# A change to a kernel

A Trainium2 kernel in raw Bass. Each change is traced through the code before it is run; then its result is given, and at the end why.

## The inputs

From the reference program:

~~~python
kernel_name = 'mk_prb_d1_jaxref_r8_9a3f7e'
_drawn_inputs = setup_inputs
def setup_inputs(seed: int=0):
    np.random.seed(seed)
    _w = jnp.asarray
    def _L0_attn_setup():
        import jax, jax.numpy as jnp
        import numpy as np
        B, S, E, H = (4, 256, 128, 16)
        D = E // H
        def _split_heads(x):
            b, s, _ = x.shape
            return x.reshape(b, s, H, D).transpose(0, 2, 1, 3)
        key = jax.random.key(seed)
        ks = jax.random.split(key, 6)
        scale = 1.0 / np.sqrt(E)
        return {'inputs': jax.random.normal(ks[0], (B, S, E), dtype=jnp.float32), 'Wq': jax.random.normal(ks[1], (E, E), dtype=jnp.float32) * scale, 'bq': jnp.zeros((E,), dtype=jnp.float32), 'Wk': jax.random.normal(ks[2], (E, E), dtype=jnp.float32) * scale, 'bk': jnp.zeros((E,), dtype=jnp.float32), 'Wv': jax.random.normal(ks[3], (E, E), dtype=jnp.float32) * scale, 'bv': jnp.zeros((E,), dtype=jnp.float32), 'Wo': jax.random.normal(ks[4], (E, E), dtype=jnp.float32) * scale, 'bo': jnp.zeros((E,), dtype=jnp.float32)}
    _L0_attn_in = _L0_attn_setup()
    def _L0_ffn_setup():
        import jax, jax.numpy as jnp
        import numpy as np
        TOP_K = 2
        key = jax.random.key(seed)
        k0, k1, k2, k3, k4 = jax.random.split(key, 5)
        B, S, D, H, E = (4, 256, 128, 256, 8)
        x = jax.random.normal(k0, (B, S, D), dtype=jnp.float32)
        router_w = jax.random.normal(k1, (E, D), dtype=jnp.float32) * D ** (-0.5)
        w_gate = jax.random.normal(k2, (E, D, H), dtype=jnp.float32) * D ** (-0.5)
        w_up = jax.random.normal(k3, (E, D, H), dtype=jnp.float32) * D ** (-0.5)
        w_down = jax.random.normal(k4, (E, H, D), dtype=jnp.float32) * H ** (-0.5)
        return {'x': x, 'router_w': router_w, 'w_gate': w_gate, 'w_up': w_up, 'w_down': w_down}
    _L0_ffn_in = _L0_ffn_setup()
    _d = {'L0_attn_inputs': _L0_attn_in['inputs'], 'L0_attn_Wq': _L0_attn_in['Wq'], 'L0_attn_bq': _L0_attn_in['bq'], 'L0_attn_Wk': _L0_attn_in['Wk'], 'L0_attn_bk': _L0_attn_in['bk'], 'L0_attn_Wv': _L0_attn_in['Wv'], 'L0_attn_bv': _L0_attn_in['bv'], 'L0_attn_Wo': _L0_attn_in['Wo'], 'L0_attn_bo': _L0_attn_in['bo'], 'L0_ffn_router_w': _L0_ffn_in['router_w'], 'L0_ffn_w_gate': _L0_ffn_in['w_gate'], 'L0_ffn_w_up': _L0_ffn_in['w_up'], 'L0_ffn_w_down': _L0_ffn_in['w_down']}
    _x0 = _d['L0_attn_inputs']
    _d['L0_attn_inputs'] = jax.random.normal(jax.random.fold_in(jax.random.key(seed), 1), (4, 1024, 128), dtype=_x0.dtype)
    del _x0
    return _d
def setup_inputs(seed=0):
    import zlib
    import numpy as np
    out = dict(_drawn_inputs(seed))
    spreads = {'L0_attn_bq': (0.0, 0.8),
     'L0_attn_bk': (0.0, 0.8),
     'L0_attn_bv': (0.0, 0.1),
     'L0_attn_bo': (0.0, 0.1)}
    factors = {}
    for name, (base, spread) in spreads.items():
        noise = np.random.default_rng([zlib.crc32(name.encode()), seed]).standard_normal(out[name].shape)
        drawn = base * np.exp(spread * noise) if base else spread * noise
        out[name] = jnp.asarray(drawn.astype(out[name].dtype))
    for name, factor in factors.items():
        out[name] = (out[name] * factor).astype(out[name].dtype)
    return out
~~~

## The kernel

This version passes the check below. Parts that the changes do not touch are left out, as marked.

~~~python
from contextlib import ExitStack
import numpy as np
import concourse.bass as bass
from concourse import mybir
F32 = mybir.dt.float32
F32R = mybir.dt.float32r
I32 = mybir.dt.int32
U32 = mybir.dt.uint32
BF16 = mybir.dt.bfloat16
ALU = mybir.AluOpType
ACT = mybir.ActivationFunctionType
AX = mybir.AxisListType
P = 128
B, S, E = 4, 1024, 128
H = 16
D = E // H
NE = 8
F = 256
T = B * S
NT = T // P
CH = 512
NC = T // CH
TPC = CH // P
KT = S // P
# ... lines 25 to 32 stand in the diff
NPB = 4
NQ = 4
XW = E + 4
SCALE = float(np.float32(1.0) / np.sqrt(np.float32(D)))
# ... lines 37 to 42 left out
TILES = 2 * NT + NE
FF0 = 28
LOADS = 16 * 8
STEPS = ((0, 0, 1, 0), (0, 1, 1, 1), (1, 0, 0, 0), (1, 1, 0, 1))
LAST_STEPS = ((0, 0, 1, 0), (0, 1, 0, 0), (1, 0, 1, 1), (1, 1, 0, 1))
def steps_of(u):
    return LAST_STEPS if u >= LAST_S else STEPS
EXPERT_AT = {FF0 + 3 * c: ("rows", c) for c in range(TILES + 2)}
for _t in range(TILES):
    EXPERT_AT[FF0 + 3 * _t + 1], EXPERT_AT[FF0 + 3 * _t + 2] = ("gate", _t), ("up", _t)
MT_AT = {KT * p + KT - LX: p for p in range(NP)}
EV_AT = {KT * p + KT - 1 + LV: p for p in range(NP)}
OT_AT = {KT * p + KT + LV: p for p in range(NP)}
AT_AT = {KT * (PPB * b + PPB) + LV + 2: b for b in range(B)}
YO_AT = {KT * (PPB * b + PPB) + LV + 3: b for b in range(B)}
UNITS = range(-LX, U + LV + 4)
REST = range(2, NC)
# ... lines 60 to 67 left out
SUM_AT = {U - 4 + b: b for b in range(B)}
RANKS_AT = -1
MATCH_AT = {7 + i: i for i in range(12)}
# ... lines 71 to 92 stand in the diff
            x_no["ranks",] = len(x_no)
        if u == IDX_AT:
# ... lines 95 to 105 stand in the diff
        ctx.enter_context(nc.allow_non_contiguous_dma(reason="bias columns"))
        def sb(name, shape, dt=F32):
            return ctx.enter_context(nc.sbuf_tensor(name, shape, dt))
        def sem(name):
            return ctx.enter_context(nc.semaphore(name))
        def sems(name, n=2):
            return [sem(f"{name}{k}") for k in range(n)]
        def dram(name, shape, dt):
            return nc.dram_tensor(name, shape, dt).ap()
# ... lines 115 to 118 left out
        x_sb = sb("x_sb", [P, NT, XW])
        v_all = sb("v_all", [P, NT, H, VC])
        qk = [sb(f"qk{s}", [P, 2, S], F32R) for s in range(NQ)]
        probs = sb("probs", [P, NPB, 2, 2, CH])
        stage = sb("stage", [P, 3, 2, 2, CH])
        qk_st, hi_st, lo_st = (stage[:, k] for k in range(3))
        in_tiles = (stage[:, :, :, :, :].rearrange("p k s z t -> p (k s z t)").bitcast(BF16)[:, 0:2 * NT * 2 * TILES]
                    .rearrange("p (k n w t) -> p k n w t", k=2, n=NT, w=2))
        gu_w = sb("gu_w", [P, 2, 2, F])
        dn_w = sb("dn_w", [P, 2, F // P, E])
        attn = sb("attn", [P, 2, 2, TPC, E])
        y_acc = sb("y_acc", [P, NT, E])
# ... lines 131 to 145 left out
        attn_T = sb("attn_T", [P, 2 * TPC, P])
        o_sb = sb("o_sb", [P, 2, CH])
        recip = sb("recip", [P, 2, TPC, 4])
        maxima = sb("maxima", [P, 2, KT, 2])
        m_parts = sb("m_parts", [P, 2, 2, 2, KT])
        m_rows = sb("m_rows", [32, 2, P])
        xg = sb("xg", [P, 4, XW])
        xg_T = sb("xg_T", [P, 2, P])
        gate_is = sb("gate_is", [P, 2, 2])
        gate = sb("gate", [P, 4])
        gu = sb("gu", [P, 2, 2, F])
        th = sb("th", [P, 2, F])
        gxu = sb("gxu", [P, F])
        hid = sb("hid", [P, 2, F])
        result = sb("result", [P, 3, E])
        xnT = sb("xnT", [P, NC, CH])
# ... lines 162 to 165 left out
        bcol = sb("bcol", [P, 4])
# ... lines 167 to 169 left out
        ident = sb("ident", [P, P])
        rank = sb("rank", [P, NE])
        before = sb("before", [P, P], BF16)
# ... lines 173 to 181 left out
        tile_f = sb("tile_f", [P, TILES])
        tile_expert = sb("tile_expert", [P, TILES], I32)
        slot_f = sb("slot_f", [P, 2, NT])
        slot_i = sb("slot_i", [P, 2, 2, NT], I32)
# ... lines 186 to 195 stand in the diff
        x_in, proj_in, small_in, wo_in = sems("x_in", B), sem("proj_in"), sem("small_in"), sem("wo_in")
        ident_step, const_step, before_step = (sem(n) for n in ("ident_step", "const_step", "before_step"))
        zeros_ready, filled_up, pads_ready, pv_zero = (
            sem(n) for n in ("zeros_ready", "filled_up", "pads_ready", "pv_zero"))
        stat_done, mom_step, var_ready, std_ready, rstd_ready = (sem(n) for n in ("stat_done", "mom_step", "var_ready", "std_ready", "rstd_ready"))
        rw_T, rw_ready, bv_ready, bo_ps, bo_ready = (sem(n) for n in ("rw_T", "rw_ready", "bv_ready", "bo_ps", "bo_ready"))
        xn_ready, xn_rest, lg_ps, iota_ready, acc_set, added = (sem(n) for n in ("xn_ready", "xn_rest", "lg_ps", "iota_ready", "acc_set", "added"))
        lg_ready, hi_ready, lo_ready = (sem(n) for n in ("lg_ready", "hi_ready", "lo_ready"))
        parts_stored = sems("parts_stored", NC)
        chosen_ready, gexp_in, gexp_out, routed, rows_ready = (sem(n) for n in (
            "chosen_ready", "gexp_in", "gexp_out", "routed", "rows_ready"))
        rows_stored, acc_in, sum_step = sem("rows_stored"), sems("acc_in", B), sem("sum_step")
        slots_known, match_step, tiles_ready, places_ready, idx_step, idx_ready = (sem(n) for n in (
            "slots_known", "match_step", "tiles_ready", "places_ready", "idx_step", "idx_ready"))
        qk_in, s_filled, s_read, x_filled, x_read = sems("qk_in", NQ), sem("s_filled"), sem("s_read"), sem("x_filled"), sem("x_read")
        pv_done, o_out, recip_ready = sem("pv_done"), sem("o_out"), sem("recip_ready")
        m_step, m_split, m_in = sem("m_step"), sem("m_split"), sems("m_in")
        gu_in, dn_in, xg_in = sems("gu_in"), sems("dn_in"), sems("xg_in", 4)
# ... lines 214 to 220 stand in the diff
        @block.sync
        def _(sp):
            def load_x(b):
                n = NT // B
                sp.dma_start(x_sb[:, b * n:(b + 1) * n, 0:E], x_t[:, b * n:(b + 1) * n, :]).then_inc(x_in[b], 16)
            load_x(0)
            sp.dma_start(wq[:, :], Wq).then_inc(proj_in, 16)
            sp.dma_start(wk[:, :], Wk).then_inc(proj_in, 16)
# ... lines 229 to 242 left out
            def load_pair(p):
# ... lines 244 to 246 left out
                for c in range(2 * b, 2 * b + 2):
                    sp.wait_ge(parts_stored[c], 80)
                t = slice(b * S, (b + 1) * S)
                for h in range(2) if p > 0 else (0,):
                    for a in range(2):
                        r = slice(64 * h + 16 * a, 64 * h + 16 * a + 16)
                        sp.dma_start(qk[s][r, 0, :].bitcast(F32),
                                     q_dram[h0 + h, :, :, t].rearrange("k d t -> (k d) t")).then_inc(qk_in[s], 16)
# ... lines 255 to 261 stand in the diff
            def expert_of(t):
                return nc.values_load(tile_expert[0:1, t:t + 1], engines=[mybir.EngineType.SP], min_val=0, max_val=NE - 1,
                                      skip_runtime_bounds_check_because="it counts how many of seven ends are passed")
            def load_gate_up(t):
                if t >= 2:
                    sp.wait_ge(s_filled, s_full("up", t - 2))
                e = expert_of(t)
                sp.dma_start(gu_w[:, t % 2, 0, :], w_gate[bass.ds(e, 1)].rearrange("a d f -> (a d) f")).then_inc(gu_in[t % 2], 16)
# ... lines 270 to 279 left out
            for u in UNITS:
# ... lines 281 to 300 left out
                if u - 1 in EXPERT_AT:
                    job, c = EXPERT_AT[u - 1]
# ... lines 303 to 318 left out
            sp.wait_ge(y_out, 16 * (B + 1))
        @block.gpsimd
        def _(pool):
            pool.memset(ident[:, :], 0.0).then_inc(ident_step, 1)
            pool.wait_ge(ident_step, 1)
            pool.affine_select(out=ident[:, :], in_=ident[:, :], compare_op=ALU.not_equal, fill=1.0, base=0,
                               pattern=[[-1, P]], channel_multiplier=1).then_inc(ident_step, 1)
            pool.wait_ge(ident_step, 2)
# ... lines 327 to 333 stand in the diff
            pool.wait_ge(iota_ready, 2)
# ... lines 335 to 352 left out
            def number_tiles(k):
# ... lines 354 to 358 left out
                pool.tensor_tensor(one, one, row_b[:, 0:1].rearrange("p (n a) -> p n a", a=1).broadcast_to([P, NT, TILES]),
                                   ALU.mult).then_inc(tiles_ready, 1)
# ... lines 361 to 366 stand in the diff
                pool.indirect_dma_start(out=xg[:, t % 4, :], out_offset=None, in_=rows_dram,
                                        in_offset=bass.IndirectOffsetOnAxis(ap=idx[:, t:t + 1], axis=0)).then_inc(xg_in[t % 4], 16)
# ... lines 369 to 372 left out
            def gate_of(t):
# ... lines 374 to 380 stand in the diff
                pool.wait_ge(gate_step, 2 * t + 2)
                pool.tensor_tensor(gate[:, s:s + 1], gate_is[:, 1, 0:1], gate_is[:, 1, 1:2], ALU.add).then_inc(gate_ready, 1)
# ... lines 383 to 389 stand in the diff
                if t >= 2:
                    pool.wait_ge(s_filled, s_full("rows", t))
# ... lines 392 to 405 stand in the diff
                    add_result(t - 1)
                if t + 3 < TILES:
                    fetch_rows(t + 3)
            add_result(TILES - 1)
        @block.scalar
        def _(act):
            act.dma_start(bcol[:, 0:1], bq.rearrange("(e a) -> e a", a=1)).then_inc(small_in, 16)
            act.dma_start(bcol[:, 1:2], bk.rearrange("(e a) -> e a", a=1)).then_inc(small_in, 16)
# ... lines 414 to 421 left out
            def norm(c):
                if c == REST[0]:
                    act.wait_ge(rstd_ready, 2)
                for j in range(TPC):
                    n = c * TPC + j
# ... lines 427 to 450 stand in the diff
                    if c + 1 < NC:
                        norm(c + 1)
                if job == "q":
# ... lines 454 to 476 left out
            for a in range(2):
                r = slice(64 + 16 * a, 64 + 16 * a + 16)
                act.dma_start(qk[0][r, 0, :].bitcast(F32), q_dram[1, :, :, 0:S].rearrange("k d t -> (k d) t")).then_inc(qk_in[0], 16)
                act.dma_start(qk[0][r, 1, :].bitcast(F32), k_dram[1, a:a + 2, :, 0:S].rearrange("k d t -> (k d) t")).then_inc(qk_in[0], 16)
            def gate_exp():
                act.wait_ge(gexp_in, 1)
                act.activation(gm[:, 2], gm[:, 1], ACT.Exp).then_inc(gexp_out, 1)
# ... lines 484 to 528 stand in the diff
                if job == "gate":
                    take_gate(c)
# ... lines 531 to 559 stand in the diff
                if u in EV_AT:
                    take_out(EV_AT[u])
                if u in MT_AT:
                    take_shift(MT_AT[u])
# ... lines 564 to 569 left out
        def _(dve):
# ... lines 571 to 591 left out
            def norm(c):
                for j in range(TPC):
                    n = c * TPC + j
                    dve.tensor_scalar(x_sb[:, n, 0:E], x_sb[:, n, 0:E], mom[:, 0, n:n + 1], mom[:, 1, n:n + 1],
                                      ALU.subtract, ALU.mult).then_inc(xn_ready, 1)
            def upper(c):
                s = c % 2
# ... lines 599 to 605 stand in the diff
                        dve.wait_ge(hi_ready, 2 * c + z + 1)
                        dve.tensor_tensor(lo_st[:, s, z, :], qk_st[:, s, z, :], hi_st[:, s, z, :], ALU.subtract).then_inc(lo_ready, 1)
            def statistics(b):
                dve.wait_ge(x_in[b], 16)
                for n in range(b * NT // B, (b + 1) * NT // B):
                    dve.bn_stats(stats[:, n, :], x_sb[:, n, 0:E]).then_inc(stat_done, 1)
            statistics(0)
            dve.wait_ge(stat_done, NT // B)
# ... lines 614 to 648 left out
            def route(part):
# ... lines 650 to 652 left out
                last = slot_map[:, 0, :, NT - 1:NT].rearrange("p e n -> p (e n)")
# ... lines 654 to 716 left out
            def match_tiles(i):
# ... lines 718 to 722 left out
                dve.tensor_tensor(in_tiles[:, k, n, 1, :], iota_b[:, 0:TILES].rearrange("p (a t) -> p a t", a=1).broadcast_to([P, 16, TILES]),
                                  tile_of[:, k, n].rearrange("p (n a) -> p n a", a=1).broadcast_to([P, 16, TILES]),
                                  ALU.is_equal).then_inc(match_step, 1)
# ... lines 726 to 732 stand in the diff
                                  ALU.is_equal).then_inc(places_ready, 1)
            def take_idx():
                i = X_NO["idx",]
# ... lines 736 to 739 left out
                dve.scalar_tensor_tensor(idx_f, two[:, 0, :], float(P), idx_f, ALU.mult, ALU.add).then_inc(x_read, 1)
# ... lines 741 to 758 left out
            def divide(p):
# ... lines 760 to 762 left out
                dve.reciprocal(recip[:, s], o[:, :, :, D:D + 1].rearrange("p n j a -> p n (j a)")).then_inc(recip_ready, 1)
                dve.wait_ge(recip_ready, p + 1)
                if hp == 0 and b >= 2:
                    dve.wait_ge(s_filled, s_full("at", b - 2, 1))
                for q in range(2):
                    ins = dve.tensor_tensor(attn[:, b % 2, q, :, 16 * hp:16 * hp + 16].rearrange("p n (h d) -> p n h d", d=D),
                                            o[:, :, q:4:2, 0:D],
                                            recip[:, s, :, q:4:2].rearrange("p n (h a) -> p n h a", a=1)
# ... lines 771 to 781 stand in the diff
                dve.wait_ge(acc_in[b], 16)
                if b == 0:
                    dve.wait_ge(bo_ready, 1)
                dve.tensor_tensor(x_sb[:, n, 0:E], x_sb[:, n, 0:E],
# ... lines 786 to 792 stand in the diff
                    for h in range(2):
                        reduce(u + LX, h)
                    if (u + LX) % KT == KT - 1:
# ... lines 796 to 819 left out
        def _(pe):
# ... lines 821 to 854 stand in the diff
                mm.then_inc(lg_ps, 1)
            def chunk_job(job, c):
                if job == "turn":
# ... lines 858 to 886 left out
            def fill(i):
                if i == 1:
                    pe.wait_ge(lg_ready, 1)
                for _ in range(FILL):
                    mm = pe.matmul(ps[:, 7, CH - P:CH], ident[:, :], ident[:, :], start=True, stop=True)
                if i == len(FILL_AT) - 1:
                    mm.then_inc(filled_up, 1)
            def ranks():
                pe.wait_ge(chosen_ready, 1)
                pe.wait_ge(before_step, 2)
                bank = x_room(X_NO["ranks",])
# ... lines 898 to 900 left out
            def slot_rows():
                bank = x_room(X_NO["idx",])
                pe.wait_ge(places_ready, 8)
                pe.wait_ge(tiles_ready, 4)
                for k in range(2):
                    for n in range(NT):
                        mm = pe.matmul(ps[:, bank, 0:2 * TILES], at_places[:, k, n, :], in_tiles[:, k, n, :, :].rearrange("p w t -> p (w t)"),
                                       start=(k == 0 and n == 0), stop=(k == 1 and n == NT - 1))
                mm.then_inc(x_filled, 1)
            def x_room(i):
# ... lines 911 to 914 left out
                elif i >= 2:
                    pe.wait_ge(x_read, i - 1)
# ... lines 917 to 933 stand in the diff
                mm = pe.matmul(ps[:, x_bank(i) + k, :], t[r, 0, qt * P:(qt + 1) * P], t[r, 1, k * CH:(k + 1) * CH],
                               start=True, stop=True)
                if k == 1:
# ... lines 937 to 943 stand in the diff
                    else:
                        pe.wait_ge(o_out, p)
                n, h0 = (p // PPB) * KT + kt, 2 * (p % PPB)
                for h in range(2):
                    for q in range(2):
                        j = 2 * h + q
                        mm = pe.matmul(ps[32 * j:32 * j + VC, 7, :], v_all[:, n, h0 + h, :], probs[:, v % NPB, q, h, :],
                                       start=(kt == 0), stop=(kt == KT - 1))
# ... lines 952 to 958 stand in the diff
                bank = x_room(X_NO["out", p])
# ... lines 960 to 1001 stand in the diff
            for u in UNITS:
                for n, (mh, k, sh, q) in enumerate(steps_of(u)):
                    for job in CHUNK_AT.get((u, n), ()):
# ... lines 1005 to 1016 stand in the diff
                    turn_shift(MT_AT[u])
# ... lines 1018 to 1030 left out
def kernel(**inputs):
# ... lines 1032 to 1035 left out
    for name in _INS:
        a = np.ascontiguousarray(inputs[name])
        arrays[name] = a
        args.append(nc.dram_tensor(name, a.shape, mybir.dt.from_np(a.dtype), kind="ExternalInput").ap())
# ... lines 1040 to 1042 left out
~~~

## The check

Each version is built for the chip and then run in the instruction-level simulator with its race detector on. The run must end, and the outputs must be finite and agree with the reference within bounds. A version can fail by a data race, a semaphore race, a deadlock, NaN or inf, wrong values, a read of memory that it has not written, or a refusal by the build. The simulator fills memory that was never written with NaN and refuses most reads of bytes that still belong to an earlier tile.

## Change 1, to the kernel above

~~~diff
--- before.py
+++ after.py
@@ -25,8 +25,7 @@
 NP = B * H // 2
 PPB = H // 2
 U = NP * KT
-ROWS_M = 34
-ROWS_S = 36
+ROWS = 64
 VC = D + 1
 LX = 11
 LV = 2
@@ -71,22 +70,33 @@
 IDX_AT = 24
 LAST_S = U - LX
 def numbers():
-    s_no, x_no = {}, {}
+    opened, filled, read, x_no = [], [], [], {}
+    def plain(job):
+        for order in (opened, filled, read):
+            order.append(job)
     for job in (("turn", 0), ("turn", 1), ("q", 0), ("k", 0), ("v", 0), ("q", 1), ("k", 1), ("v", 1)):
-        s_no[job] = len(s_no)
+        plain(job)
     for u in UNITS:
-        for n, (mh, _, sh, q) in enumerate(steps_of(u)):
+        for n in range(4):
             for job in CHUNK_AT.get((u, n), ()):
                 if job[0] != "lg":
-                    s_no[job] = len(s_no)
-            if n == 2 and u in EXPERT_AT:
-                s_no[EXPERT_AT[u]] = len(s_no)
-            if 0 <= u < U:
-                s_no["score", u, sh, q] = len(s_no)
+                    plain(job)
+            mh, _, sh, q = steps_of(u)[n]
+            scores = [("score", u, sh, q)] if 0 <= u < U else []
+            piece = [EXPERT_AT[u]] if u in EXPERT_AT else []
+            read.extend(scores)
+            if u < LAST_S:
+                opened.extend((piece if n == 2 else []) + scores)
+                filled.extend((piece if n == 3 else []) + scores)
+            else:
+                opened.extend(scores + (piece if n == 2 else []))
+                filled.extend(scores + (piece if n == 3 else []))
             if 0 <= u + LX < U and ("max", u + LX, mh) not in x_no:
                 x_no["max", u + LX, mh] = len(x_no)
+        if u in EXPERT_AT:
+            read.append(EXPERT_AT[u])
         if u in MT_AT:
-            s_no["shift", MT_AT[u]] = len(s_no)
+            plain(("shift", MT_AT[u]))
         if u in OT_AT:
             x_no["out", OT_AT[u]] = len(x_no)
         if u == RANKS_AT:
@@ -95,11 +105,21 @@
             x_no["idx",] = len(x_no)
         for a in range(2):
             if u in AT_AT:
-                s_no["at", AT_AT[u], a] = len(s_no)
+                plain(("at", AT_AT[u], a))
             if u in YO_AT:
-                s_no["yo", YO_AT[u], a] = len(s_no)
-    return s_no, x_no
-S_NO, X_NO = numbers()
+                plain(("yo", YO_AT[u], a))
+    read_no = {job: n for n, job in enumerate(read)}
+    last = {bank: (bank - 3, None) for bank in range(3)}
+    bank_of, freed_by = {}, {}
+    for job in opened:
+        if job == ("score", LAST_S, LAST_STEPS[0][2], LAST_STEPS[0][3]):
+            newest = max(when for when, _ in last.values())
+            last.update({bank: (newest + bank / 8, "maxima") for bank in (4, 5, 6)})
+        bank_of[job] = min(last, key=lambda bank: last[bank][0])
+        freed_by[job] = last[bank_of[job]][1]
+        last[bank_of[job]] = (read_no[job], job)
+    return {job: n for n, job in enumerate(filled)}, read_no, bank_of, freed_by, x_no
+FILL_NO, READ_NO, BANK_OF, FREED_BY, X_NO = numbers()
 def build(nc, x, Wq, bq, Wk, bk, Wv, bv, Wo, bo, router_w, w_gate, w_up, w_down, out):
     ctx = ExitStack()
     with ctx:
@@ -186,10 +206,6 @@
         ps = ctx.enter_context(nc.psum_tensor("ps", [P, 8, CH], F32))
         x_t = x.rearrange("b (m p) e -> p (b m) e", p=P)
         out_t = out.rearrange("b (m p) e -> p (b m) e", p=P)
-        first_wide = S_NO["score", LAST_S, LAST_STEPS[0][2], LAST_STEPS[0][3]]
-        wide = [first_wide % 3, (first_wide + 1) % 3, (first_wide + 2) % 3, 4, 5, 6]
-        def s_bank(j):
-            return j % 3 if j < first_wide else wide[(j - first_wide) % 6]
         def x_bank(i):
             return 3 + 2 * (i % 2) if i <= last_max else 3
         last_max = X_NO["max", U - 1, 1]
@@ -214,7 +230,9 @@
         gate_step, gate_ready, hid_step, hid_ready = (sem(n) for n in ("gate_step", "gate_ready", "hid_step", "hid_ready"))
         y_ready, last_ready, y_out = sem("y_ready"), sem("last_ready"), sem("y_out")
         def s_full(*job):
-            return S_NO[job] + 1
+            return FILL_NO[job] + 1
+        def s_taken(*job):
+            return READ_NO[job] + 1
         def x_full(*job):
             return X_NO[job] + 1
         block = ctx.enter_context(nc.Block())
@@ -255,7 +273,7 @@
                         sp.dma_start(qk[s][r, 1, :].bitcast(F32),
                                      k_dram[h0 + h, a:a + 2, :, t].rearrange("k d t -> (k d) t")).then_inc(qk_in[s], 16)
             def shift_rows(p):
-                sp.wait_ge(s_read, s_full("shift", p))
+                sp.wait_ge(s_read, s_taken("shift", p))
                 for h in range(2):
                     sp.dma_start(qk[p % NQ][64 * h + 34:64 * h + 36, 0, :].bitcast(F32),
                                  m_rows[16 * h:16 * h + 16, p % 2, :]).then_inc(m_in[p % 2], 16)
@@ -327,7 +345,7 @@
             for s in range(NQ):
                 for h in range(2):
                     for z in range(2):
-                        pool.memset(qk[s][64 * h + 32:64 * h + 36, z, :].bitcast(F32), float(z)).then_inc(pads_ready, 1)
+                        pool.memset(qk[s][64 * h + 32:64 * h + 64, z, :].bitcast(F32), float(z)).then_inc(pads_ready, 1)
                         pool.wait_ge(pads_ready, 4 * s + 2 * h + z + 1)
             pool.iota(iota_i[:, :], [[1, P]], base=0, channel_multiplier=0).then_inc(iota_ready, 1)
             pool.iota(row_i[:, :], [[0, 1]], base=0, channel_multiplier=1).then_inc(iota_ready, 1)
@@ -361,6 +379,13 @@
                 pool.wait_ge(tiles_ready, 2 * k + 2)
             for k in range(2):
                 number_tiles(k)
+            def clear_shift(p):
+                pool.wait_ge(s_filled, s_full("score", KT * (p - NQ) + KT - 1, 0, 1))
+                for h in range(2):
+                    pool.memset(qk[p % NQ][64 * h + 32:64 * h + 36, 0, :].bitcast(F32), 0.0).then_inc(pads_ready, 1)
+                    pool.wait_ge(pads_ready, 4 * NQ + 2 * (p - NQ) + h + 1)
+            clear_shift(NQ)
+            clear_shift(NQ + 1)
             def fetch_rows(t):
                 if t >= 4:
                     pool.wait_ge(s_filled, s_full("rows", t - 4))
@@ -374,7 +399,7 @@
                 s = t % 4
                 pool.wait_ge(xg_in[s], 16 * (t // 4 + 1))
                 if t >= 4:
-                    pool.wait_ge(s_read, s_full("rows", t - 2))
+                    pool.wait_ge(s_read, s_taken("rows", t - 2))
                 pool.tensor_scalar(gate_is[:, 0, :], xg[:, s, E:E + 2], tile_f[:, t:t + 1], None, ALU.is_equal).then_inc(gate_step, 1)
                 pool.wait_ge(gate_step, 2 * t + 1)
                 pool.tensor_tensor(gate_is[:, 1, :], gate_is[:, 0, :], xg[:, s, E + 2:E + 4], ALU.mult).then_inc(gate_step, 1)
@@ -383,7 +408,7 @@
                 pool.wait_ge(gate_ready, t + 1)
             def hidden(t):
                 s = t % 2
-                pool.wait_ge(s_read, s_full("up", t))
+                pool.wait_ge(s_read, s_taken("up", t))
                 pool.tensor_tensor(gxu[:, :], gu[:, s, 0, :], gu[:, s, 1, :], ALU.mult).then_inc(hid_step, 1)
                 pool.tensor_scalar(th[:, s, :], th[:, s, :], 1.0, 0.5, ALU.add, ALU.mult).then_inc(hid_step, 1)
                 pool.wait_ge(hid_step, 2 * t + 2)
@@ -392,14 +417,18 @@
                 pool.tensor_tensor(hid[:, s, :], gxu[:, :], th[:, s, :], ALU.mult).then_inc(hid_ready, 1)
                 pool.wait_ge(hid_ready, t + 1)
             def add_result(t):
-                pool.wait_ge(s_read, s_full("rows", t + 2))
+                pool.wait_ge(s_read, s_taken("rows", t + 2))
                 if t == 0:
                     pool.wait_ge(acc_set, 32)
                 else:
                     pool.wait_ge(added, 16 * t)
                 pool.indirect_dma_start(out=acc_dram, out_offset=bass.IndirectOffsetOnAxis(ap=idx[:, t:t + 1], axis=0),
                                         in_=result[:, t % 3, :], in_offset=None, compute_op=ALU.add).then_inc(added, 16)
+            cleared = NQ + 2
             for t in range(TILES):
+                if cleared < NP and KT * (cleared - NQ + 1) <= FF0 + 3 * t - 1:
+                    clear_shift(cleared)
+                    cleared += 1
                 gate_of(t)
                 hidden(t)
                 if t >= 1:
@@ -427,24 +456,24 @@
                     act.activation(x_sb[:, n, 0:E], x_sb[:, n, 0:E], ACT.Identity, scale=mom[:, 1, n:n + 1],
                                    bias=mom[:, 5, n:n + 1]).then_inc(xn_rest, 1)
             def take_turn(c):
-                j = S_NO["turn", c]
-                act.wait_ge(s_filled, j + 1)
-                act.activation(xnT[:, c, :], ps[:, s_bank(j), :], ACT.Copy).then_inc(s_read, 1)
+                job = ("turn", c)
+                act.wait_ge(s_filled, s_full(*job))
+                act.activation(xnT[:, c, :], ps[:, BANK_OF[job], :], ACT.Copy).then_inc(s_read, 1)
             def take_q(c):
-                j = S_NO["q", c]
+                job = ("q", c)
                 if c >= 2:
                     act.wait_ge(lo_ready, 2 * c - 2)
-                act.wait_ge(s_filled, j + 1)
-                act.activation(qk_st[:, c % 2, 0, :], ps[:, s_bank(j), :], ACT.Identity, bias=bcol[:, 3:4], scale=SCALE).then_inc(s_read, 1)
+                act.wait_ge(s_filled, s_full(*job))
+                act.activation(qk_st[:, c % 2, 0, :], ps[:, BANK_OF[job], :], ACT.Identity, bias=bcol[:, 3:4], scale=SCALE).then_inc(s_read, 1)
             def take_k(c):
-                j = S_NO["k", c]
-                act.wait_ge(s_filled, j + 1)
-                act.activation(qk_st[:, c % 2, 1, :], ps[:, s_bank(j), :], ACT.Identity, bias=bcol[:, 1:2]).then_inc(s_read, 1)
+                job = ("k", c)
+                act.wait_ge(s_filled, s_full(*job))
+                act.activation(qk_st[:, c % 2, 1, :], ps[:, BANK_OF[job], :], ACT.Identity, bias=bcol[:, 1:2]).then_inc(s_read, 1)
             def take_v(c):
-                j = S_NO["v", c]
-                act.wait_ge(s_filled, j + 1)
+                job = ("v", c)
+                act.wait_ge(s_filled, s_full(*job))
                 act.activation(v_all[:, c * TPC:(c + 1) * TPC, :, 0:D],
-                               ps[:, s_bank(j), :].rearrange("p (n h d) -> p n h d", h=H, d=D), ACT.Copy).then_inc(s_read, 1)
+                               ps[:, BANK_OF[job], :].rearrange("p (n h d) -> p n h d", h=H, d=D), ACT.Copy).then_inc(s_read, 1)
             def take_chunk_job(job, c):
                 if job == "turn":
                     take_turn(c)
@@ -484,45 +513,45 @@
             def weights(u, h, q):
                 if u >= NPB:
                     act.wait_ge(pv_done, u - NPB + 1)
-                j = S_NO["score", u, h, q]
-                act.wait_ge(s_filled, j + 1)
-                act.activation(probs[:, u % NPB, q, h, :], ps[:, s_bank(j), :], ACT.Exp).then_inc(s_read, 1)
+                job = ("score", u, h, q)
+                act.wait_ge(s_filled, s_full(*job))
+                act.activation(probs[:, u % NPB, q, h, :], ps[:, BANK_OF[job], :], ACT.Exp).then_inc(s_read, 1)
             def take_out(p):
                 act.wait_ge(pv_done, KT * p + KT)
                 if p >= 2:
                     act.wait_ge(x_filled, x_full("out", p - 2))
                 act.activation(o_sb[:, p % 2, :], ps[:, 7, :], ACT.Copy).then_inc(o_out, 1)
             def take_shift(p):
-                j = S_NO["shift", p]
-                act.wait_ge(s_filled, j + 1)
+                job = ("shift", p)
+                act.wait_ge(s_filled, s_full(*job))
                 if p >= 2:
                     act.wait_ge(m_in[p % 2], 32 * (p // 2))
-                act.activation(m_rows[:, p % 2, :], ps[0:32, s_bank(j), 0:P], ACT.Copy).then_inc(s_read, 1)
+                act.activation(m_rows[:, p % 2, :], ps[0:32, BANK_OF[job], 0:P], ACT.Copy).then_inc(s_read, 1)
             def take_rows(c):
-                j = S_NO["rows", c]
-                act.wait_ge(s_filled, j + 1)
+                job = ("rows", c)
+                act.wait_ge(s_filled, s_full(*job))
                 if c < TILES:
                     if c >= 2:
                         act.wait_ge(s_filled, s_full("up", c - 2))
-                    ins = act.activation(xg_T[:, c % 2, :], ps[:, s_bank(j), 0:P], ACT.Copy)
+                    ins = act.activation(xg_T[:, c % 2, :], ps[:, BANK_OF[job], 0:P], ACT.Copy)
                 if c >= 2:
                     t = c - 2
                     act.wait_ge(gate_ready, t + 1)
                     if t >= 3:
                         act.wait_ge(added, 16 * (t - 2))
-                    ins = act.activation(result[:, t % 3, :], ps[:, s_bank(j), P:P + E], ACT.Copy, scale=gate[:, t % 4:t % 4 + 1])
+                    ins = act.activation(result[:, t % 3, :], ps[:, BANK_OF[job], P:P + E], ACT.Copy, scale=gate[:, t % 4:t % 4 + 1])
                 ins.then_inc(s_read, 1)
             def take_gate(t):
-                j, s = S_NO["gate", t], t % 2
-                act.wait_ge(s_filled, j + 1)
+                job, s = ("gate", t), t % 2
+                act.wait_ge(s_filled, s_full(*job))
                 if t >= 2:
                     act.wait_ge(hid_ready, t - 1)
-                act.activation(th[:, s, :], ps[:, s_bank(j), 0:F], ACT.Tanh, scale=0.5)
-                act.activation(gu[:, s, 0, :], ps[:, s_bank(j), 0:F], ACT.Copy).then_inc(s_read, 1)
+                act.activation(th[:, s, :], ps[:, BANK_OF[job], 0:F], ACT.Tanh, scale=0.5)
+                act.activation(gu[:, s, 0, :], ps[:, BANK_OF[job], 0:F], ACT.Copy).then_inc(s_read, 1)
             def take_up(t):
-                j = S_NO["up", t]
-                act.wait_ge(s_filled, j + 1)
-                act.activation(gu[:, t % 2, 1, :], ps[:, s_bank(j), 0:F], ACT.Copy).then_inc(s_read, 1)
+                job = ("up", t)
+                act.wait_ge(s_filled, s_full(*job))
+                act.activation(gu[:, t % 2, 1, :], ps[:, BANK_OF[job], 0:F], ACT.Copy).then_inc(s_read, 1)
             def take_expert(job, c):
                 if job == "rows":
                     take_rows(c)
@@ -531,29 +560,29 @@
                 if job == "up":
                     take_up(c)
             def take_attn(b, a):
-                j = S_NO["at", b, a]
-                act.wait_ge(s_filled, j + 1)
+                job = ("at", b, a)
+                act.wait_ge(s_filled, s_full(*job))
                 if b >= 1:
                     act.wait_ge(s_filled, s_full("yo", b - 1, a))
-                act.activation(attn_T[:, a * TPC:(a + 1) * TPC, :].rearrange("p n q -> p (n q)"), ps[:, s_bank(j), :], ACT.Copy).then_inc(s_read, 1)
+                act.activation(attn_T[:, a * TPC:(a + 1) * TPC, :].rearrange("p n q -> p (n q)"), ps[:, BANK_OF[job], :], ACT.Copy).then_inc(s_read, 1)
             def take_proj(b, a):
-                j, n = S_NO["yo", b, a], (2 * b + a) * TPC
+                job, n = ("yo", b, a), (2 * b + a) * TPC
                 if b == 0 and a == 0:
                     act.wait_ge(rows_ready, 4)
                     act.wait_ge(rows_stored, 32)
                     act.wait_ge(idx_ready, 1)
-                act.wait_ge(s_filled, j + 1)
-                act.activation(y_acc[:, n:n + TPC, :].rearrange("p n q -> p (n q)"), ps[:, s_bank(j), :], ACT.Copy).then_inc(s_read, 1)
+                act.wait_ge(s_filled, s_full(*job))
+                act.activation(y_acc[:, n:n + TPC, :].rearrange("p n q -> p (n q)"), ps[:, BANK_OF[job], :], ACT.Copy).then_inc(s_read, 1)
             for u in UNITS:
                 if u == RANKS_AT:
                     gate_exp()
                 for n, (_, _, h, q) in enumerate(steps_of(u)):
                     for job in CHUNK_AT.get((u, n), ()):
                         take_chunk_job(*job)
-                    if n == 2 and u in EXPERT_AT:
-                        take_expert(*EXPERT_AT[u])
                     if 0 <= u < U:
                         weights(u, h, q)
+                if u in EXPERT_AT:
+                    take_expert(*EXPERT_AT[u])
                 if u == LOGITS_AT:
                     act.wait_ge(lg_ps, NC)
                     act.activation(lg[:, :, :].rearrange("p n e -> p (n e)"), ps[:, 7, 0:NT * NE], ACT.Copy).then_inc(lg_ready, 1)
@@ -599,7 +628,7 @@
                 if c >= 2:
                     dve.wait_ge(parts_stored[c - 2], 80)
                 for z in range(2):
-                    dve.wait_ge(s_read, s_full("qk"[z], c))
+                    dve.wait_ge(s_read, s_taken("qk"[z], c))
                     dve.tensor_scalar(hi_st[:, s, z, :].bitcast(I32), qk_st[:, s, z, :].bitcast(I32), TOP, None,
                                       ALU.bitwise_and).then_inc(hi_ready, 1)
                     if c < 2:
@@ -726,7 +755,7 @@
             def match_places(i):
                 k, n = i // 4, slice(8 * (i % 4), 8 * (i % 4) + 8)
                 if i == 0:
-                    dve.wait_ge(s_read, s_full("v", NC - 1))
+                    dve.wait_ge(s_read, s_taken("v", NC - 1))
                     dve.wait_ge(lg_ready, 1)
                 dve.tensor_tensor(at_places[:, k, n, :], iota_b[:, :].rearrange("p (a r) -> p a r", a=1).broadcast_to([P, 8, P]),
                                   place_of[:, k, n].rearrange("p (n a) -> p n a", a=1).broadcast_to([P, 8, P]),
@@ -771,11 +800,11 @@
                                             .broadcast_to([P, TPC, 2, D]), ALU.mult)
                 ins.then_inc(x_read, 1)
             def last_sum(a):
-                j, n = S_NO["yo", B - 1, a], (2 * (B - 1) + a) * TPC
-                dve.wait_ge(s_filled, j + 1)
+                job, n = ("yo", B - 1, a), (2 * (B - 1) + a) * TPC
+                dve.wait_ge(s_filled, s_full(*job))
                 if a == 0:
                     dve.wait_ge(sum_step, B)
-                dve.tensor_tensor(y_acc[:, n:n + TPC, :], x_sb[:, n:n + TPC, 0:E], ps[:, s_bank(j), :].rearrange("p (n e) -> p n e", e=E),
+                dve.tensor_tensor(y_acc[:, n:n + TPC, :], x_sb[:, n:n + TPC, 0:E], ps[:, BANK_OF[job], :].rearrange("p (n e) -> p n e", e=E),
                                   ALU.add).then_inc(last_ready, 1)
             def sum_batch(b):
                 n = slice(b * NT // B, (b + 1) * NT // B)
@@ -786,7 +815,7 @@
                                   bo_row[:, :].rearrange("p (a e) -> p a e", a=1).broadcast_to([P, NT // B, E]), ALU.add).then_inc(sum_step, 1)
                 if b < B - 1:
                     dve.wait_ge(sum_step, b + 1)
-                    dve.wait_ge(s_read, s_full("yo", b, 1))
+                    dve.wait_ge(s_read, s_taken("yo", b, 1))
                     dve.tensor_tensor(y_acc[:, n, :], y_acc[:, n, :], x_sb[:, n, 0:E], ALU.add).then_inc(y_ready, 1)
             for u in UNITS:
                 if 0 <= u + LX < U:
@@ -821,34 +850,33 @@
             pe.wait_ge(ident_step, 2)
             for _ in range(WARM):
                 pe.matmul(ps[:, 6, 0:P], ident[:, :], ident[:, :], start=True, stop=True)
-            def s_room(j):
-                if j >= first_wide + 6:
-                    pe.wait_ge(s_read, j - 5)
-                elif j >= first_wide + 3:
+            def s_room(*job):
+                before_it = FREED_BY[job]
+                if before_it == "maxima":
                     pe.wait_ge(x_read, last_max + 1)
-                elif j >= 3:
-                    pe.wait_ge(s_read, j - 2)
-                return s_bank(j)
+                elif before_it is not None:
+                    pe.wait_ge(s_read, s_taken(*before_it))
+                return BANK_OF[job]
             def turn_norm(c):
                 if c < 2:
                     pe.wait_ge(xn_ready, (c + 1) * TPC)
                 else:
                     pe.wait_ge(xn_rest, (c - 1) * TPC)
-                bank = s_room(S_NO["turn", c])
+                bank = s_room("turn", c)
                 for j in range(TPC):
                     mm = pe.transpose(ps[:, bank, j * P:(j + 1) * P], x_sb[:, c * TPC + j, 0:E], ident[:, :])
                 mm.then_inc(s_filled, 1)
             def project(job, c, weights):
-                pe.wait_ge(s_read, s_full("turn", c))
-                bank = s_room(S_NO[job, c])
+                pe.wait_ge(s_read, s_taken("turn", c))
+                bank = s_room(job, c)
                 pe.matmul(ps[:, bank, :], weights[:, :], xnT[:, c, :], start=True, stop=True).then_inc(s_filled, 1)
             def project_v(c):
-                bank = s_room(S_NO["v", c])
+                bank = s_room("v", c)
                 for j in range(TPC):
                     mm = pe.matmul(ps[:, bank, j * E:(j + 1) * E], xnT[:, c, j * P:(j + 1) * P], wv[:, :], start=True, stop=True)
                 mm.then_inc(s_filled, 1)
             def logits(c):
-                pe.wait_ge(s_read, s_full("turn", c))
+                pe.wait_ge(s_read, s_taken("turn", c))
                 for n in range(c * TPC, (c + 1) * TPC):
                     mm = pe.matmul(ps[:, 7, n * NE:(n + 1) * NE], xnT[:, c, (n - c * TPC) * P:(n - c * TPC + 1) * P], rw_cols[:, :],
                                    start=True, stop=True)
@@ -917,17 +945,18 @@
                 return x_bank(i)
             def score(u, h, q):
                 p, kt = u // KT, u % KT
-                t, r = qk[p % NQ], slice(64 * h, 64 * h + ROWS_S)
+                t, r = qk[p % NQ], slice(64 * h, 64 * h + ROWS)
                 if kt == 0 and (h, q) == steps_of(u)[0][2:]:
                     pe.wait_ge(m_in[p % 2], 32 * (p // 2 + 1))
-                bank = s_room(S_NO["score", u, h, q])
+                bank = s_room("score", u, h, q)
                 pe.matmul(ps[:, bank, :], t[r, 1, kt * P:(kt + 1) * P], t[r, 0, q * CH:(q + 1) * CH],
                           start=True, stop=True).then_inc(s_filled, 1)
             def find_max(x, h, k):
                 p, qt = x // KT, x % KT
-                t, r = qk[p % NQ], slice(64 * h, 64 * h + ROWS_M)
+                t, r = qk[p % NQ], slice(64 * h, 64 * h + ROWS)
                 if qt == 0 and h == 0 and k == 0:
                     pe.wait_ge(qk_in[p % NQ], LOADS * (p // NQ + 1))
+                    pe.wait_ge(pads_ready, 4 * NQ + 2 * max(p - NQ + 1, 0))
                 i = X_NO["max", x, h]
                 if k == 0:
                     x_room(i)
@@ -937,7 +966,7 @@
                     mm.then_inc(x_filled, 1)
             def weigh(v):
                 p, kt = v // KT, v % KT
-                pe.wait_ge(s_read, s_full("score", v, 0, 1))
+                pe.wait_ge(s_read, s_taken("score", v, 0, 1))
                 if kt == 0:
                     if p == 0:
                         pe.wait_ge(pv_zero, 1)
@@ -952,7 +981,7 @@
                 mm.then_inc(pv_done, 1)
             def turn_shift(p):
                 pe.wait_ge(m_split, p + 1)
-                bank = s_room(S_NO["shift", p])
+                bank = s_room("shift", p)
                 pe.transpose(ps[0:32, bank, 0:P], m_parts[:, p % 2].rearrange("p h k t -> p (h k t)"), ident[:, :]).then_inc(s_filled, 1)
             def turn_out(p):
                 pe.wait_ge(o_out, p + 1)
@@ -960,42 +989,41 @@
                 for n in range(TPC):
                     mm = pe.transpose(ps[:, bank, n * P:(n + 1) * P], o_sb[:, p % 2, n * P:(n + 1) * P], ident[:, :])
                 mm.then_inc(x_filled, 1)
-            def down_and_rows(c):
-                bank = s_room(S_NO["rows", c])
-                if c >= 2:
-                    t, s = c - 2, c % 2
-                    pe.wait_ge(dn_in[s], 16 * (t // 2 + 1))
-                    pe.wait_ge(hid_ready, t + 1)
+            def expert_half(job, c, h):
+                r = slice(64 * h, 64 * h + 64)
+                bank = s_room(job, c) if h == 0 else BANK_OF[job, c]
+                if job == "rows":
+                    if c >= 2:
+                        t, s = c - 2, c % 2
+                        if h == 0:
+                            pe.wait_ge(dn_in[s], 16 * (t // 2 + 1))
+                            pe.wait_ge(hid_ready, t + 1)
+                        for f in range(F // P):
+                            mm = pe.matmul(ps[:, bank, P:P + E], hid[r, s, f * P:(f + 1) * P], dn_w[r, s, f, :],
+                                           start=(h == 0 and f == 0), stop=(h == 1 and f == F // P - 1))
+                    if c < TILES:
+                        if h == 0:
+                            pe.wait_ge(xg_in[c % 4], 16 * (c // 4 + 1))
+                        mm = pe.transpose(ps[:, bank, 64 * h:64 * h + 64], xg[r, c % 4, 0:E], ident[r, r])
+                else:
+                    s, a = c % 2, ("gate", "up").index(job)
+                    if h == 0:
+                        pe.wait_ge(gu_in[s], 32 * (c // 2 + 1))
+                        pe.wait_ge(s_read, s_taken("rows", c))
                     for f in range(F // P):
-                        mm = pe.matmul(ps[:, bank, P:P + E], hid[:, s, f * P:(f + 1) * P], dn_w[:, s, f, :],
-                                       start=(f == 0), stop=(f == F // P - 1))
-                if c < TILES:
-                    pe.wait_ge(xg_in[c % 4], 16 * (c // 4 + 1))
-                    mm = pe.transpose(ps[:, bank, 0:P], xg[:, c % 4, 0:E], ident[:, :])
-                mm.then_inc(s_filled, 1)
-            def half_hidden(job, t):
-                s, a = t % 2, ("gate", "up").index(job)
-                pe.wait_ge(gu_in[s], 32 * (t // 2 + 1))
-                pe.wait_ge(s_read, s_full("rows", t))
-                bank = s_room(S_NO[job, t])
-                for f in range(F // P):
-                    mm = pe.matmul(ps[:, bank, f * P:(f + 1) * P], gu_w[:, s, a, f * P:(f + 1) * P], xg_T[:, s, :],
-                                   start=True, stop=True)
-                mm.then_inc(s_filled, 1)
-            def expert(job, c):
-                if job == "rows":
-                    down_and_rows(c)
-                else:
-                    half_hidden(job, c)
+                        mm = pe.matmul(ps[:, bank, f * P:(f + 1) * P], gu_w[r, s, a, f * P:(f + 1) * P], xg_T[r, s, :],
+                                       start=(h == 0), stop=(h == 1))
+                if h == 1:
+                    mm.then_inc(s_filled, 1)
             def turn_attn(b, a):
                 pe.wait_ge(x_read, x_full("out", PPB * b + PPB - 1))
-                bank = s_room(S_NO["at", b, a])
+                bank = s_room("at", b, a)
                 for n in range(TPC):
                     mm = pe.transpose(ps[:, bank, n * P:(n + 1) * P], attn[:, b % 2, a, n, :], ident[:, :])
                 mm.then_inc(s_filled, 1)
             def project_attn(b, a):
-                pe.wait_ge(s_read, s_full("at", b, a))
-                bank = s_room(S_NO["yo", b, a])
+                pe.wait_ge(s_read, s_taken("at", b, a))
+                bank = s_room("yo", b, a)
                 for n in range(TPC):
                     mm = pe.matmul(ps[:, bank, n * E:(n + 1) * E], attn_T[:, a * TPC + n, :], wo[:, :], start=True, stop=True)
                 mm.then_inc(s_filled, 1)
@@ -1005,12 +1033,27 @@
                         chunk_job(*job)
                     if (u, n) in FILL_AT:
                         fill(FILL_AT.index((u, n)))
-                    if n == 2 and u in EXPERT_AT:
-                        expert(*EXPERT_AT[u])
-                    if 0 <= u + LX < U:
-                        find_max(u + LX, mh, k)
-                    if 0 <= u < U:
-                        score(u, sh, q)
+                    if u in EXPERT_AT and n == 2:
+                        if u < LAST_S:
+                            find_max(u + LX, mh, k)
+                            expert_half(*EXPERT_AT[u], 0)
+                            find_max(u + LX, *steps_of(u)[3][0:2])
+                            score(u, sh, q)
+                        else:
+                            score(u, sh, q)
+                            expert_half(*EXPERT_AT[u], 0)
+                    elif u in EXPERT_AT and n == 3:
+                        if u < LAST_S:
+                            expert_half(*EXPERT_AT[u], 1)
+                            score(u, sh, q)
+                        else:
+                            score(u, sh, q)
+                            expert_half(*EXPERT_AT[u], 1)
+                    else:
+                        if 0 <= u + LX < U:
+                            find_max(u + LX, mh, k)
+                        if 0 <= u < U:
+                            score(u, sh, q)
                 if 0 <= u - LV < U:
                     weigh(u - LV)
                 if u in MT_AT:
~~~

### Trace

1. The hunks, in order.
- `ROWS_M`/`ROWS_S` (34/36) become `ROWS = 64`.
- `numbers()` now gives a fill order, a read order, a bank per job (`BANK_OF`) and the job that freed it (`FREED_BY`), over banks 0-2, then also 4-6.
- `s_bank`, `wide` and `first_wide` go; `s_taken` is added for waits on `s_read`.
- `shift_rows`, gate, hidden, `add_result`, `upper`, `match_places` and `sum_batch` change only the name of the count.
- The pad memset covers partitions 64h+32 to 64h+63 of each `qk` slot.
- New `clear_shift(p)` on Pool zeroes rows 64h+32..35 of the q side and increments `pads_ready`.
- The ACT takers use `BANK_OF`; `take_expert` moves behind all four scores of a unit.
- PE: `s_room` waits by `FREED_BY`; score and `find_max` use 64 rows; `find_max` waits on `pads_ready`.
- `down_and_rows` and `half_hidden` become `expert_half(job, c, h)`, splitting the contraction into partitions 0-63 and 64-127 of one bank, at n = 2 and n = 3.

2. Do rows 36-63 hold written, harmless data? `pool.memset(qk[s][64 * h + 32:64 * h + 64, z, :]..., float(z))` gives q = 0 and k = 1, a product of 0. Pads make 4·2·2 = 16 increments, and `find_max` for p = 0 waits for 4·4 + 0 = 16. Written before read.

3. `find_max` now includes rows 34-35, which hold the shift of pair p-4. Is the zero there in time? For p = 4 the wait is 16 + 2 = 18, which needs both memsets of `clear_shift(4)`. That call waits on the fill of score (7, 0, 1); both step tables end with sh = 0, q = 1, so it is the last score of pair 0. The new shift of pair 4 arrives only after all maxima of pair 4, through `turn_shift`, ACT and the SP DMA. Ordered on both sides.

4. Can Pool's clears deadlock? KT = 8, NP = 32, U = 256, TILES = 72. Maxima of pair p start at u = 8p-11, while the clear waits for unit 8p-25. In the loop, `cleared` = 6 passes at t = 0 (24 <= 27), 7 at t = 2 (32 <= 33), 8 at t = 5 (40 <= 42) and 31 at t = 66 (224 <= 225). A clear in trip t waits for a unit at most FF0+3t-2, and `hid_ready` of t is first needed at FF0+3t+6. For p = 8, Pool reaches the clear near unit 43, and the maxima need it at 53. No cycle appears in the printed lines; some Pool lines before `fetch_rows` are left out.

5. Bank assignment. The piece takes the oldest, s2 takes s0's bank, s3 takes s1's. ACT reads s0, s1, s2, s3, piece, as `read` says. PE fills s0, s1, s2, piece, s3, as `filled` says (piece appended at n = 3 before the score). At s3 the open piece has a later read number than s1 and s2, so its bank is not chosen. For u = 247, the only piece at or above LAST_S = 245, scores come first in both places. Banks 4-6 wait on `x_read >= last_max + 1`. The counts agree.

6. `find_max` issue: at n = 2 the pieces (1,0) and (1,1) are both issued, and the n = 3 branch issues none. All four parts are still issued once. The last gate or up is `up` 71 at 243, and rows 72 at 244, below LAST_S, so `u + LX < U` holds.

7. The halves lie in different row tiles (0-63, 64-127) and write the same bank. The Trainium skill's PSUM page says row tiles must not write one bank at once. Below `LAST_S`, between the halves stand `find_max(…,1,1)` on rows 64-127 and `score(u,0,0)` on rows 0-63. The score shares the first half's row tile and starts behind it; the TensorE page states that matmuls start and complete in program order. Any overlap is limited to the first half's drain, behind a 512-column matmul. No collision is established.

8. How does the accumulation across halves start in gate and up? The code is `ps[:, bank, f * P:(f + 1) * P]` with `start=(h == 0), stop=(h == 1)`. Tracing h = 0:
- f = 0, start: clears the bank's bits, writes columns 0-127, sets their bits.
- f = 1, start: the PSUM page states that `first_mm` clears `has_written` over the entire 2 KiB bank in the written quadrants. M = 128, so all four quadrants. Bits of columns 0-127 fall; only those of 128-255 are set.

The intervening `find_max` and score go to other banks and do not restore them. Then h = 1:
- f = 0, no start: the bits of columns 0-127 are clear, so it overwrites. The sum over partitions 0-63 is lost.
- f = 1, no start: bits set, adds properly.

So gate and up hidden features 0-127 contain only the upper 64 of 128 input features. This holds for every tile t on every schedule. The old form closed each group in one matmul and had no such dependence.

9. The rows bank for c >= 2: h = 0 runs two down matmuls into P:P+E with start on f = 0 only, then `pe.transpose(ps[:, bank, 64 * h:64 * h + 64], ...)` into the same bank. Does the transpose clear bits? The builder's flag for a transpose is not printed. If it starts a group, the down bits at columns 128-255 are cleared and h = 1 overwrites half of the down sum too. The transposed data itself never accumulates and lands correctly: `ident[r, r]` is a 64×64 identity on matching partitions. The finding of step 8 does not depend on this.

10. Would the loss be finite and visible? The overwritten values are ordinary partial sums, so no NaN. ACT takes tanh and a copy of them, `hidden` multiplies, and `add_result` adds the outcome to `acc_dram`. Half of each expert's hidden units lose about half the variance of both gate and up, an error of the order of the FFN output. Routing and attention remain right.

11. Weighing. Steps 2-6 close the new pads, clears, banks and counts. Step 7 is at most a timing possibility. Step 8 is certain for all 72 tiles. The forecast is that the run ends and the outputs are finite but wrong.

Verdict before the run: it gives wrong values (chance of passing: 6 in 100).

### Result

The version failed with a data race.

~~~text
PsumBankConflict: PSUM bank conflict (core 0): PE WRITE(ps) and the earlier PE WRITE(ps) both use PSUM bank 0, partitions 0-31, and nothing orders them: the earlier instruction is PE instruction #646 and engine PE is only synchronized with PE instructions through #642. PSUM collision: two Tensor Engine matmuls from different row tiles (stationary operands at SBUF partitions 0 and 64, tiling mode 64x128) write the same PSUM bank quadrant (partitions 0-127 and 0-127) without ordering. The PE array runs different row tiles of one tiling mode concurrently; on trn2 this is NRT error 1004 (PSUM_COLLISION) at 4 or more fp32 columns per matmul and silently wrong sums at 1-2 columns.
Prior Instruction I-10778 :  PE Matmult wait:S[xg_in0]>=16 out=[dt.float32@ps_set:[[4096, 128], [1, 64]]] in=[dt.float32@ident_set:[[128, 64], [1, 64]], dt.float32@xg_set:[[528, 64], [1, 128]]] start_tensor_calc=True stop_tensor_calc=True is_transpose=True tile_size=(64, 128) tile_position=(0, 0) 
Current Instruction I-10782 :  PE Matmult out=[dt.float32@ps_set+64:[[4096, 128], [1, 64]]] in=[dt.float32@ident_set+8256:[[128, 64], [1, 64]], dt.float32@xg_set+33792:[[528, 64], [1, 128]]] start_tensor_calc=True stop_tensor_calc=True is_transpose=True tile_size=(64, 128) tile_position=(64, 0)  update:S[s_filled]++1
~~~

## Why change 1 failed

Another version passed the same check. Against the failing version:

~~~diff
--- before.py
+++ after.py
@@ -49,6 +49,7 @@
 EXPERT_AT = {FF0 + 3 * c: ("rows", c) for c in range(TILES + 2)}
 for _t in range(TILES):
     EXPERT_AT[FF0 + 3 * _t + 1], EXPERT_AT[FF0 + 3 * _t + 2] = ("gate", _t), ("up", _t)
+HALF_NO = {EXPERT_AT[u]: n for n, u in enumerate(sorted(EXPERT_AT))}
 MT_AT = {KT * p + KT - LX: p for p in range(NP)}
 EV_AT = {KT * p + KT - 1 + LV: p for p in range(NP)}
 OT_AT = {KT * p + KT + LV: p for p in range(NP)}
@@ -228,7 +229,7 @@
         m_step, m_split, m_in = sem("m_step"), sem("m_split"), sems("m_in")
         gu_in, dn_in, xg_in = sems("gu_in"), sems("dn_in"), sems("xg_in", 4)
         gate_step, gate_ready, hid_step, hid_ready = (sem(n) for n in ("gate_step", "gate_ready", "hid_step", "hid_ready"))
-        y_ready, last_ready, y_out = sem("y_ready"), sem("last_ready"), sem("y_out")
+        y_ready, last_ready, y_out, half_done = sem("y_ready"), sem("last_ready"), sem("y_out"), sem("half_done")
         def s_full(*job):
             return FILL_NO[job] + 1
         def s_taken(*job):
@@ -991,7 +992,11 @@
                 mm.then_inc(x_filled, 1)
             def expert_half(job, c, h):
                 r = slice(64 * h, 64 * h + 64)
-                bank = s_room(job, c) if h == 0 else BANK_OF[job, c]
+                if h == 0:
+                    bank = s_room(job, c)
+                else:
+                    bank = BANK_OF[job, c]
+                    pe.wait_ge(half_done, HALF_NO[job, c] + 1)
                 if job == "rows":
                     if c >= 2:
                         t, s = c - 2, c % 2
@@ -1000,11 +1005,12 @@
                             pe.wait_ge(hid_ready, t + 1)
                         for f in range(F // P):
                             mm = pe.matmul(ps[:, bank, P:P + E], hid[r, s, f * P:(f + 1) * P], dn_w[r, s, f, :],
-                                           start=(h == 0 and f == 0), stop=(h == 1 and f == F // P - 1))
+                                           start=(h == 0 and f == 0), stop=(h == 1 and f == F // P - 1 and c >= TILES))
                     if c < TILES:
                         if h == 0:
                             pe.wait_ge(xg_in[c % 4], 16 * (c // 4 + 1))
-                        mm = pe.transpose(ps[:, bank, 64 * h:64 * h + 64], xg[r, c % 4, 0:E], ident[r, r])
+                        mm = pe.matmul(ps[:, bank, 64 * h:64 * h + 64], xg[r, c % 4, 0:E], ident[r, r],
+                                       start=(h == 0 and c < 2), stop=(h == 1))
                 else:
                     s, a = c % 2, ("gate", "up").index(job)
                     if h == 0:
@@ -1012,9 +1018,8 @@
                         pe.wait_ge(s_read, s_taken("rows", c))
                     for f in range(F // P):
                         mm = pe.matmul(ps[:, bank, f * P:(f + 1) * P], gu_w[r, s, a, f * P:(f + 1) * P], xg_T[r, s, :],
-                                       start=(h == 0), stop=(h == 1))
-                if h == 1:
-                    mm.then_inc(s_filled, 1)
+                                       start=(h == 0 and f == 0), stop=(h == 1 and f == F // P - 1))
+                mm.then_inc(half_done if h == 0 else s_filled, 1)
             def turn_attn(b, a):
                 pe.wait_ge(x_read, x_full("out", PPB * b + PPB - 1))
                 bank = s_room("at", b, a)
~~~

At unit 28 `expert_half("rows", 0, 0)` transposes rows 0-63 of `xg` into `ps` bank 0 (tile_position (0, 0)). Then come `find_max(u + LX, *steps_of(u)[3][0:2])` and `score(u, sh, q)`, and `expert_half(..., 1)` transposes rows 64-127 into the same bank (tile_position (64, 0)). Both outputs cover partitions 0-127, so all four quadrants are shared.

The second half takes `BANK_OF[job, c]` with no wait, and PE is synchronized with itself only through #642, before #646. The deciding rule is in the message and on the Trainium skill's PSUM page: different row tiles may not write one bank together, and software must order them. The old `xg[:, c % 4, 0:E]` and full-height weights used all 128 rows, one row tile.

The repair increments `half_done` on the first half's last matmul, and the second half waits for `HALF_NO[job, c] + 1` (1 for this piece). Matmuls complete in program order, so this is a cure.

On a chip, overlapping halves give error 1004 at this width. Whether the intervening `find_max` keeps these two apart depends on pass lengths and drain: unclear, not run.

The trace in hindsight. Step 7 went wrong. It named the right pair, then closed on "matmuls start and complete in program order" and "No collision is established". Ordered starts and ends do not forbid overlap: the TensorE page has row tiles running concurrently, starting about 4 ns apart. The intervening score starts behind the first half in its row tile, but it is not a wait for the first half's completion, so it gives no ordering to rely on. The printed `r = slice(64 * h, 64 * h + 64)`, the shared bank and the missing PE wait showed the breach. Step 11 reduced it to a timing possibility.

Step 8's lost sum follows from the PSUM page's bank-wide `first_mm`, but no run reached it. The passing version lacks it: `start=(h == 0 and f == 0)`. Step 9 left the transpose's flag open; the message prints `start_tensor_calc=True`, so the down sum was likely damaged too, for c from 2 to 71 (rows 72 and 73 have no transpose). The passing version uses a plain matmul with `start=(h == 0 and c < 2)`.

The counts in steps 2 to 6 hold on recount.

To carry over. When a contraction is split into partition halves that write one PSUM bank and quadrant, look for a wait or an explicit drain between the halves: program order on TensorE does not order different row tiles of one tiling mode. Then check that, where several groups are open at once in one bank and quadrant, no matmul there after the first has `start`.
